# Recommendation tower: embedding gather, pairwise dot interactions, three-layer MLP

A Trainium2 kernel in raw Bass, and a series of changes to it. Each change is traced through the code, then its result is given.

GpSimd gathers embedding rows into the `rows` ring, SP and ACT fetch three row sets singly, and PE transposes each fetch but the last into one of two `xt_ps` banks; the last is split between `xt_ps` and `hot_ps`. DVE copies the fetches in pairs to `xt` and, after the first block, `last_xt`, with ACT taking half of the last fetch, and PE multiplies every group with itself into one of three `gram_ps` slots. Rows of four small tables come from one-hot matmuls in `hot_ps`, which ACT copies out and places beside the gathered rows. DVE and ACT copy finished parts of `gram_ps` to `z`, and PE runs the MLP by blocks, the last block in four sets whose partial sums are added through `sums` and `adder`. Counting semaphores such as `transposed`, `xt_ready`, `gram_done`, `z_dve`, `z_act` and `set_copied` order the engines.

## The inputs

The reference program's inputs, by name, type and shape:

~~~text
dense_ctx: float32 [512, 16]
ids: int32 [512, 32]
tbl_0: float32 [12500, 256]
tbl_1: float32 [1000, 256]
tbl_2: float32 [1000, 256]
tbl_3: float32 [1250, 256]
tbl_4: float32 [12500, 256]
tbl_5: float32 [12500, 256]
tbl_6: float32 [12500, 256]
tbl_7: float32 [1000, 256]
tbl_8: float32 [12500, 256]
tbl_9: float32 [1000, 256]
tbl_10: float32 [1250, 256]
tbl_11: float32 [1250, 256]
tbl_12: float32 [1000, 256]
tbl_13: float32 [1250, 256]
tbl_14: float32 [1000, 256]
tbl_15: float32 [1000, 256]
tbl_16: float32 [12500, 256]
tbl_17: float32 [1250, 256]
tbl_18: float32 [12500, 256]
tbl_19: float32 [1250, 256]
tbl_20: float32 [12500, 256]
tbl_21: float32 [1250, 256]
tbl_22: float32 [1250, 256]
tbl_23: float32 [1000, 256]
tbl_24: float32 [1000, 256]
tbl_25: float32 [1250, 256]
tbl_26: float32 [1250, 256]
tbl_27: float32 [1250, 256]
tbl_28: float32 [1250, 256]
tbl_29: float32 [1250, 256]
tbl_30: float32 [1000, 256]
tbl_31: float32 [1000, 256]
W_top1: float32 [512, 512]
b_top1: float32 [512]
W_top2: float32 [512, 256]
b_top2: float32 [256]
W_top3: float32 [256, 1]
~~~

## The kernel

This version passes the check below.

~~~python
from contextlib import ExitStack
import concourse.bass as bass
from concourse import mybir
F32 = mybir.dt.float32
I32 = mybir.dt.int32
U8 = mybir.dt.uint8
ALU = mybir.AluOpType
ACT = mybir.ActivationFunctionType
P = 128
FIELDS = 32
QUADS = P // FIELDS
BATCH = 512
DIM = 256
CHUNKS = DIM // P
GROUPS = BATCH // QUADS
SLOTS = FIELDS // QUADS
H1 = 512
H2 = 256
N1 = H1 // P
N2 = H2 // P
DENSE = 16
ROW_BYTES = DIM * 4
BLOCK = 128
BLOCKS = BATCH // BLOCK
BLOCK_GROUPS = BLOCK // QUADS
HOTS = (0, 4, 4, 2)
HOT = max(HOTS)
HOT_CHUNKS = 8
HOT_BATCH = BATCH - BLOCK
UNIT = tuple((l, b) for b in range(BLOCKS - 1) for l in range(HOT - HOTS[b + 1], HOT))
UNITS = len(UNIT)
UNIT_STEPS = HOT_CHUNKS * CHUNKS
MASKS = 3
COLD = tuple(FIELDS - hot for hot in HOTS)
OWN = tuple(QUADS * cold for cold in COLD)
BLOCK_FETCHES = tuple(BLOCK_GROUPS - hot for hot in HOTS)
FIRST_FETCH = tuple(sum(BLOCK_FETCHES[:b]) for b in range(BLOCKS))
FETCHES = sum(BLOCK_FETCHES)
PAIRS = FETCHES // 2
RING = 24
PARTS = tuple((BLOCK_GROUPS * b + first, BLOCK_GROUPS * b + end) for b in range(BLOCKS)
              for first, end in (((0, 16), (16, 32)) if b < BLOCKS - 1 else
                                 ((0, 8), (8, 16), (16, 24), (24, 32))))
SET = 32
SETS = BLOCK // SET
FIRST_SET = len(PARTS) - SETS
HALF = FIELDS // 2
FOURS = HALF // QUADS
PACKED = FOURS + 1
ALONE = ((3, 15, 0), (2, 11, 60))
MOVED = ((1, 7, 20, 0), (0, 3, 24, 1))
DENSE_ALONE = 104
MOVES = len(ALONE) + len(MOVED)
SINGLE = (43, 83, 109)
SP_ROWS = 320
ACT_ROWS = P * len(SINGLE) - SP_ROWS
ACT_ROW_PAIRS = range(10, 42)
LOAD = 32
GATHERED = tuple(n for n in range(FETCHES) if n not in SINGLE)
FIRST_IDLE_PASSES = (26, 36)
SET_AT = {52: 0, 55: 1}
SUM_AT = {56: 0, 57: 1}
def block_of(fetch):
    return max(b for b in range(BLOCKS) if fetch >= FIRST_FETCH[b])
def group_of(fetch):
    b = block_of(fetch)
    return BLOCK_GROUPS * b + fetch - FIRST_FETCH[b]
def groups_by(pair):
    fetch = 2 * pair + 2
    return group_of(fetch) if fetch < FETCHES else GROUPS
def last_pair(b):
    return (FIRST_FETCH[b] + BLOCK_FETCHES[b]) // 2 - 1
def dots_by_pair():
    at = {}
    for part, (_, end) in enumerate(PARTS[:-1]):
        ready = next(pair for pair in range(PAIRS) if groups_by(pair) >= end)
        if part >= FIRST_SET:
            first, pieces = ready + 1, ((0, 4), (4, 8))
        elif end == BLOCK_GROUPS * (BLOCKS - 1):
            first, pieces = ready + 2, ((0, 4), (4, 8))
        else:
            first, pieces = ready + 2, ((0, 2), (2, 4), (4, 6), (6, 8))
        for i, piece in enumerate(pieces):
            at.setdefault(first + i, []).append((part, piece))
    return at
DOTS_AT = dots_by_pair()
MOVE_AT = {**{21 + n: ((0, n),) for n in range(MOVES)}, **{35 + n: ((1, n),) for n in range(MOVES)},
           47: ((2, 0), (2, 1)), 48: ((2, 2), (2, 3))}
def mlp_stages():
    at = {}
    for n in range(2 * N1):
        at.setdefault(26 + n, []).append(("h1", 0, n // 2, n % 2, 2))
    for m in range(N2):
        at.setdefault(35 + m, []).append(("h2", 0, m))
    at.setdefault(38, []).append(("y", 0))
    for n in range(N1):
        at.setdefault(40 + n, []).append(("h1", 1, n // 2, n % 2, 2))
    for m in range(2, N1):
        at.setdefault(42 + m, []).append(("h1", 1, m, 0, 1))
    for m in range(N2):
        at.setdefault(47, []).append(("h2", 1, m))
    at.setdefault(49, []).append(("y", 1))
    for m in range(N1):
        at.setdefault(49 + m, []).append(("h1", 2, m, 0, 1))
    for m in range(N2):
        at.setdefault(54, []).append(("h2", 2, m))
    at.setdefault(55, []).append(("y", 2))
    return at
MLP_AT = mlp_stages()
def lookups_by_pair():
    at = {}
    pair = 1
    for unit in range(UNITS):
        first = 0
        for steps in (5, 5, 6) if unit in (0, 1, 2, 7) else (3, 3, 3, 3, 4) if unit > 7 else (4, 4, 4, 4):
            at[pair] = (unit, first, first + steps)
            first += steps
            pair += 1
    return at
LOOKUP_AT = lookups_by_pair()
UNIT_END = {unit: pair for pair, (unit, _, end) in LOOKUP_AT.items() if end == UNIT_STEPS}
FIRST_USE = {l: min(n for n, (table, _) in enumerate(UNIT) if table == l) for l, _ in UNIT}
UNIT_START = {unit: pair for pair, (unit, first, _) in LOOKUP_AT.items() if first == 0}
LOAD_AT = {1: ("table", 1, 0), 2: ("table", 1, 1), 4: ("table", 2, 0), 5: ("table", 2, 1), 6: ("ids", 1),
           7: ("table", 3, 0), 8: ("table", 3, 1), 9: ("ids", 2),
           **{10 + n: ("w1_packed", n) for n in range(PACKED)}, 16: ("w2",),
           **{24 + n: ("w1", n) for n in range(SLOTS)}}
def tower_kernel(nc, ids, single_ids, hot_ids, hot_tables, tables, dense, w1, w1_packed, w2, vectors, y):
    with ExitStack() as ctx:
        def sb(name, shape, dt=F32):
            return ctx.enter_context(nc.sbuf_tensor(name, shape, dt))
        def psum(name, shape):
            return ctx.enter_context(nc.psum_tensor(name, shape, F32))
        def sem(name):
            return ctx.enter_context(nc.semaphore(name))
        ids_sb = sb("ids_sb", [P, 2, FETCHES], I32)
        idx = sb("idx", [P, FETCHES], I32)
        ident = sb("ident", [P, P])
        rows = sb("rows", [P, RING, DIM])
        single_sb = sb("single_sb", [1, 2, SP_ROWS + ACT_ROWS], I32)
        row_at = sb("row_at", [1, SP_ROWS + ACT_ROWS], I32)
        single_rows = sb("single_rows", [P, len(SINGLE), DIM])
        hot_ids_sb = sb("hot_ids_sb", [P, BLOCKS - 1, HOT, BLOCK], I32)
        hot_number_i = sb("hot_number_i", [P, HOT_CHUNKS], I32)
        hot_number = sb("hot_number", [P, HOT_CHUNKS])
        hot_sb = sb("hot_sb", [P, HOT, HOT_CHUNKS, DIM])
        mask = sb("mask", [P, MASKS, HOT_CHUNKS, BLOCK])
        hot_xt = sb("hot_xt", [P, CHUNKS, HOT_BATCH, HOT])
        xt = sb("xt", [P, 2, CHUNKS, 2, QUADS, FIELDS])
        last_xt = sb("last_xt", [P, BLOCKS - 1, CHUNKS, HOT, QUADS, FIELDS])
        z = sb("z", [P, SLOTS, BATCH])
        z_alone = sb("z_alone", [P, BATCH - BLOCK])
        w1_sb = sb("w1_sb", [P, SLOTS, H1])
        w1_packed_sb = sb("w1_packed_sb", [P, PACKED, H1])
        w2_sb = sb("w2_sb", [P, N1, H2])
        vec_sb = sb("vec_sb", [P, N1 + 2 * N2])
        h1 = sb("h1", [P, N1, BLOCK])
        sums = sb("sums", [P, SETS, H1])
        adder = sb("adder", [P, SET])
        h2 = sb("h2", [P, N2, BLOCK])
        y_row = sb("y_row", [1, BATCH])
        single_u8 = single_rows[:].bitcast(U8)
        tables_u8 = tables.rearrange("r d -> (r d)").bitcast(U8)
        b1 = vec_sb[:, 0:N1]
        b2 = vec_sb[:, N1:N1 + N2]
        w3 = vec_sb[:, N1 + N2:N1 + 2 * N2]
        xt_ps = psum("xt_ps", [P, 2, CHUNKS, 2, P])
        gram_ps = psum("gram_ps", [P, 3, 16, FIELDS])
        hot_ps = psum("hot_ps", [P, 4, BLOCK])
        act_ps = psum("act_ps", [P, 4, BLOCK])
        dve_ps = psum("dve_ps", [P, 4, BLOCK])
        h1_ps = [act_ps[:, 0, :], dve_ps[:, 0, :], act_ps[:, 1, :], dve_ps[:, 1, :]]
        h2_ps = [act_ps[:, 2, :], dve_ps[:, 2, :]]
        y_ps = dve_ps[0:1, 3, :]
        hot_bank = hot_ps[:].rearrange("p a b -> p (a b)")
        last_ps = [xt_ps[:, PAIRS % 2, 0, 0, :], hot_ps[:, 0, :]]
        last_shared_ps = [xt_ps[:, PAIRS % 2, 0:1, 0:1, OWN[-1]:P], hot_ps[:, 0:1, OWN[-1]:P].unsqueeze(1)]
        last_banks = [gram_ps[:, n].rearrange("p a b -> p (a b)")[:, 0:H1 // 2]
                      for n in ((len(PARTS) - 2) % 3, (len(PARTS) - 3) % 3)]
        ids_loaded = sem("ids_loaded")
        single_loaded = sem("single_loaded")
        hot_ids_loaded = [sem(f"hot_ids_loaded_{n}") for n in range(BLOCKS - 1)]
        hot_loaded = [[sem(f"hot_loaded_{l}_{n}") for n in range(2)] for l in range(HOT)]
        dense_loaded = sem("dense_loaded")
        w1_loaded = sem("w1_loaded")
        w1_packed_loaded = sem("w1_packed_loaded")
        z_zeroed = sem("z_zeroed")
        dense_alone_loaded = sem("dense_alone_loaded")
        moved = [sem(f"moved_{b}") for b in range(BLOCKS - 1)]
        w2_loaded = sem("w2_loaded")
        vec_loaded = sem("vec_loaded")
        idx_ready = sem("idx_ready")
        row_summed = sem("row_summed")
        row_at_ready = sem("row_at_ready")
        ident_zeroed = sem("ident_zeroed")
        ident_ready = sem("ident_ready")
        numbered = sem("numbered")
        number_ready = sem("number_ready")
        mask_ready = sem("mask_ready")
        looked_up = sem("looked_up")
        hot_copied = sem("hot_copied")
        rows_landed = [sem(f"rows_landed_{n}") for n in range(RING)]
        single_landed = [sem(f"single_landed_{n}") for n in range(len(SINGLE))]
        transposed = sem("transposed")
        xt_ready = sem("xt_ready")
        xt_last_dve = sem("xt_last_dve")
        xt_last_act = sem("xt_last_act")
        hot_placed = sem("hot_placed")
        hot_placed_last = sem("hot_placed_last")
        gram_done = sem("gram_done")
        adder_ready = sem("adder_ready")
        set_done = sem("set_done")
        set_copied = sem("set_copied")
        last_set_done = sem("last_set_done")
        last_set_act = sem("last_set_act")
        last_set_dve = sem("last_set_dve")
        z_dve = sem("z_dve")
        z_act = sem("z_act")
        h1_done = sem("h1_done")
        h1_act = sem("h1_act")
        h1_dve = sem("h1_dve")
        h2_done = sem("h2_done")
        h2_act = sem("h2_act")
        h2_dve = sem("h2_dve")
        y_done = sem("y_done")
        y_copied = sem("y_copied")
        y_stored = sem("y_stored")
        z_by_quad = z[:].rearrange("p s (g q) -> p q g s", q=QUADS)
        def copy_dots(copy, quads, part, piece):
            first, end = PARTS[part]
            for q, jq in [(q, jq) for q in quads for jq in range(QUADS)][piece[0]:piece[1]]:
                if first < BLOCK_GROUPS * (BLOCKS - 1):
                    last = copy(
                        z_by_quad[FIELDS * jq:FIELDS * (jq + 1), q, first:end, :].rearrange(
                            "p g (h s) -> p g h s", s=FOURS),
                        gram_ps[FIELDS * q:FIELDS * (q + 1), part % 3, 0:end - first, :].rearrange(
                            "p g (h j s) -> p j g h s", j=QUADS, s=FOURS)[:, jq])
                    continue
                lo = 1 if jq == 0 else 0
                last = copy(
                    z_by_quad[FIELDS * jq:FIELDS * (jq + 1), q, first:end, lo:SLOTS],
                    gram_ps[FIELDS * q:FIELDS * (q + 1), part % 3, 0:end - first, SLOTS * jq + lo:SLOTS * (jq + 1)])
            return last
        def copy_own(copy, pair, places):
            bank = pair % 2
            if block_of(2 * pair) == 0:
                return copy(xt[:, bank, :, places].rearrange("p k l q f -> p (k l q f)"),
                            xt_ps[:, bank, :, places].rearrange("p k l r -> p (k l r)"))
            b = block_of(2 * pair)
            return copy(xt[:, bank, :, places].rearrange("p k l q f -> p (k l) q f")[:, :, :, 0:COLD[b]],
                        xt_ps[:, bank, :, places, 0:OWN[b]].rearrange("p k l (q f) -> p (k l) q f", q=QUADS))
        def copy_shared(copy, fetch, ps, chunks, count):
            b = block_of(fetch)
            field = fetch - FIRST_FETCH[b]
            to = last_xt[:, b - 1, chunks, 0:HOTS[b]].rearrange("p k g q f -> p k (g q) f")
            return copy(to[:, :, :, field:field + count].rearrange("p k s f -> p k f s"), ps)
        def place_hot(copy, pair):
            s = QUADS * group_of(2 * pair) - BLOCK
            b = block_of(2 * pair)
            return copy(xt[:, pair % 2].rearrange("p k l q f -> p k (l q) f")[:, :, :, COLD[b]:FIELDS],
                        hot_xt[:, :, s:s + 2 * QUADS, HOT - HOTS[b]:HOT])
        def place_hot_last(copy, b):
            s = BLOCK * b - QUADS * HOTS[b]
            return copy(last_xt[:, b - 1, :, 0:HOTS[b]].rearrange("p k g q f -> p k (g q) f")[:, :, :, COLD[b]:FIELDS],
                        hot_xt[:, :, s:s + QUADS * HOTS[b], HOT - HOTS[b]:HOT])
        def fetch_rows(engine, kind, lo, hi):
            _, starts = nc.values_load_multi_w_load_instructions(
                row_at[:, lo:hi], engines=[kind], min_val=0, max_val=(tables.shape[0] - 1) * ROW_BYTES,
                skip_runtime_bounds_check_because="each DMA checks its own address against the table's end")
            for n, start in enumerate(starts):
                at, p = divmod(lo + n, P)
                yield engine.dma_start(single_u8[p:p + 1, at, :], tables_u8[bass.ds(start, ROW_BYTES)]
                                       ).then_inc(single_landed[at], 16)
        block = ctx.enter_context(nc.Block())
        @block.sync
        def _(sp):
            sp.dma_start(ids_sb[:], ids).then_inc(ids_loaded, 16)
            sp.dma_start(single_sb[:], single_ids).then_inc(single_loaded, 16)
            sp.wait_ge(row_at_ready, 1)
            for lo in range(0, SP_ROWS, LOAD):
                for _ in fetch_rows(sp, mybir.EngineType.SP, lo, min(lo + LOAD, SP_ROWS)):
                    pass
            sp.wait_ge(y_copied, BLOCKS)
            sp.dma_start(y.rearrange("b o -> o b"), y_row[:]).then_inc(y_stored, 16)
            sp.wait_ge(y_stored, 16)
        @block.gpsimd
        def _(pool):
            nc.gpsimd.iota(hot_number_i[:], pattern=[[1, HOT_CHUNKS]], base=0,
                           channel_multiplier=HOT_CHUNKS).then_inc(numbered, 1)
            nc.gpsimd.memset(ident[:], 0.0).then_inc(ident_zeroed, 1)
            pool.wait_ge(ident_zeroed, 1)
            nc.gpsimd.affine_select(out=ident[:], in_=ident[:], compare_op=ALU.not_equal, fill=1.0,
                                    base=0, pattern=[[-1, P]], channel_multiplier=1).then_inc(ident_ready, 1)
            pool.wait_ge(idx_ready, 1)
            for n, fetch in enumerate(GATHERED):
                if n == RING:
                    pool.wait_ge(idx_ready, 2)
                if n >= RING:
                    pool.wait_ge(transposed, GATHERED[n - RING] + 1)
                pool.indirect_dma_start(rows[:, n % RING, :], None, tables,
                                        bass.IndirectOffsetOnAxis(idx[:, fetch:fetch + 1], 0)
                                        ).then_inc(rows_landed[n % RING], 16)
        @block.tensor
        def _(pe):
            def fetched(fetch):
                if fetch in SINGLE:
                    n = SINGLE.index(fetch)
                    pe.wait_ge(single_landed[n], 16 * P)
                    return single_rows[:, n, :]
                n = GATHERED.index(fetch)
                pe.wait_ge(rows_landed[n % RING], 16 * (n // RING + 1))
                return rows[:, n % RING, :]
            def transpose_fetch(fetch):
                x = fetched(fetch)
                for k in range(CHUNKS):
                    last = nc.tensor.transpose(xt_ps[:, fetch // 2 % 2, k, fetch % 2, :], x[:, P * k:P * (k + 1)],
                                               ident[:])
                last.then_inc(transposed, 1)
            def gram_group(g, group_xt):
                part = max(n for n in range(len(PARTS)) if g >= PARTS[n][0])
                at = g - PARTS[part][0]
                if at == 0 and part >= 3:
                    pe.wait_ge(z_dve, part - 2)
                    pe.wait_ge(z_act, part - 2)
                for k in range(CHUNKS):
                    for q in range(QUADS):
                        x = group_xt[:, k, q, :]
                        last = nc.tensor.matmul(gram_ps[FIELDS * q:FIELDS * (q + 1), part % 3, at, :],
                                                x, x, start=(k == 0), stop=(k == CHUNKS - 1))
                last.then_inc(gram_done, 1)
            def gram_fetch(fetch):
                gram_group(group_of(fetch), xt[:, fetch // 2 % 2, :, fetch % 2])
            def gram_last(b):
                pe.wait_ge(hot_placed_last, b)
                for n in range(HOTS[b]):
                    gram_group(BLOCK_GROUPS * (b + 1) - HOTS[b] + n, last_xt[:, b - 1, :, n])
            def wait_placed(pair):
                if block_of(2 * pair) > 0:
                    pe.wait_ge(hot_placed, pair - last_pair(0))
            def gram_pair(pair):
                pe.wait_ge(xt_ready, pair + 1)
                wait_placed(pair)
                for place in range(2):
                    gram_fetch(2 * pair + place)
                b = block_of(2 * pair)
                if b and pair == last_pair(b):
                    gram_last(b)
            def look_up(unit, first, end):
                l, b = UNIT[unit]
                for step in range(first, end):
                    k, c = divmod(step, HOT_CHUNKS)
                    if step == 0:
                        pe.wait_ge(mask_ready, unit + 1)
                        if unit:
                            pe.wait_ge(hot_copied, unit)
                    if unit == FIRST_USE[l] and k == 0 and c % (HOT_CHUNKS // 2) == 0:
                        pe.wait_ge(hot_loaded[l][2 * c // HOT_CHUNKS], 16)
                    last = nc.tensor.matmul(hot_ps[:, k, :], hot_sb[:, l, c, P * k:P * (k + 1)],
                                            mask[:, unit % MASKS, c, :],
                                            start=(c == 0), stop=(c == HOT_CHUNKS - 1))
                if end == UNIT_STEPS:
                    last.then_inc(looked_up, 1)
            def idle(passes):
                for _ in range(passes):
                    nc.tensor.transpose(hot_ps[:, 0, :], ident[:], ident[:])
            def h1_part(b, m, n, count):
                if n == 0:
                    if m == 0 and b:
                        pe.wait_ge(h2_act, b)
                    elif m == 1 and b:
                        pe.wait_ge(y_copied, b)
                    elif m >= 2:
                        pe.wait_ge(h1_dve if m % 2 else h1_act, 2 * b + 1)
                if n == 0 and m == 0:
                    parts = sum(end <= BLOCK_GROUPS * (b + 1) for _, end in PARTS)
                    pe.wait_ge(z_dve, parts)
                    pe.wait_ge(z_act, parts)
                    if b == 0:
                        pe.wait_ge(dense_alone_loaded, 16)
                        pe.wait_ge(w1_packed_loaded, 16 * PACKED)
                    pe.wait_ge(moved[b], 16 * MOVES)
                middle = PACKED - PACKED // count
                for s in range(middle * n, PACKED if n == count - 1 else middle):
                    samples = slice(BLOCK * b, BLOCK * (b + 1))
                    last = nc.tensor.matmul(h1_ps[m], w1_packed_sb[:, s, P * m:P * (m + 1)],
                                            z[:, FOURS + s, samples] if s < FOURS else z_alone[:, samples],
                                            start=(s == 0), stop=(s == PACKED - 1))
                if n == count - 1:
                    last.then_inc(h1_done, 1)
            def multiply_set(n, ps, features):
                if n == 0:
                    pe.wait_ge(dense_loaded, 16)
                    pe.wait_ge(w1_loaded, 16 * SLOTS)
                pe.wait_ge(z_dve, FIRST_SET + n + 1)
                pe.wait_ge(z_act, FIRST_SET + n + 1)
                first = BLOCK * (BLOCKS - 1) + SET * n
                for s in range(SLOTS):
                    q = s % QUADS
                    last = nc.tensor.matmul(ps[SET * q:SET * (q + 1), :], z[:, s, first:first + SET],
                                            w1_sb[:, s, features], start=(s < QUADS), stop=(s >= QUADS))
                return last
            def first_sets(n):
                if n:
                    pe.wait_ge(set_copied, n)
                multiply_set(n, hot_bank, slice(0, H1)).then_inc(set_done, 1)
            def add_set(n, m):
                return nc.tensor.matmul(h1_ps[m][:, SET * n:SET * (n + 1)], sums[:, n, P * m:P * (m + 1)], adder[:])
            def add_first_set(n):
                pe.wait_ge(h2_act, BLOCKS - 1)
                pe.wait_ge(y_copied, BLOCKS - 1)
                pe.wait_ge(adder_ready, 1)
                pe.wait_ge(set_copied, n + 1)
                for m in range(N1):
                    add_set(n, m)
            def h2_part(b, m):
                if b == 0:
                    pe.wait_ge(w2_loaded, 16)
                pe.wait_ge(h1_act, 2 * b + 2)
                for k in (0, 2, 1, 3):
                    if m == 0 and k % 2:
                        pe.wait_ge(h1_dve, 2 * b + k // 2 + 1)
                    last = nc.tensor.matmul(h2_ps[m], w2_sb[:, k, P * m:P * (m + 1)],
                                            h1[:, k, :], start=(k == 0), stop=(k == N1 - 1))
                last.then_inc(h2_done, 1)
            def y_all(b):
                if b == 0:
                    pe.wait_ge(vec_loaded, 16)
                pe.wait_ge(h2_dve, b + 1)
                for m in reversed(range(N2)):
                    if m == 0:
                        pe.wait_ge(h2_act, b + 1)
                    last = nc.tensor.matmul(y_ps, w3[:, m:m + 1], h2[:, m, :],
                                            start=(m == N2 - 1), stop=(m == 0))
                last.then_inc(y_done, 1)
            def mlp_at(pair):
                for kind, *what in MLP_AT.get(pair, ()):
                    if kind == "h1":
                        h1_part(*what)
                    elif kind == "h2":
                        h2_part(*what)
                    else:
                        y_all(*what)
            pe.wait_ge(ident_ready, 1)
            idle(FIRST_IDLE_PASSES[0])
            for place in range(2):
                transpose_fetch(place)
            idle(FIRST_IDLE_PASSES[1])
            for pair in range(1, PAIRS - 1):
                for place in range(2):
                    transpose_fetch(2 * pair + place)
                gram_pair(pair - 1)
                if pair in LOOKUP_AT:
                    look_up(*LOOKUP_AT[pair])
                mlp_at(pair)
                if pair in SET_AT:
                    first_sets(SET_AT[pair])
                if pair in SUM_AT:
                    add_first_set(SUM_AT[pair])
            gram_pair(PAIRS - 2)
            transpose_fetch(FETCHES - 2)
            x = fetched(FETCHES - 1)
            for k in range(CHUNKS):
                last = nc.tensor.transpose(last_ps[k], x[:, P * k:P * (k + 1)], ident[:])
            last.then_inc(transposed, 1)
            pe.wait_ge(xt_ready, PAIRS)
            wait_placed(PAIRS - 1)
            gram_fetch(FETCHES - 2)
            pe.wait_ge(xt_last_dve, 1)
            pe.wait_ge(xt_last_act, 1)
            gram_fetch(FETCHES - 1)
            gram_last(BLOCKS - 1)
            first_sets(SETS - 2)
            for n, ps in enumerate(last_banks):
                multiply_set(SETS - 1, ps, slice(H1 // 2 * n, H1 // 2 * (n + 1))).then_inc(last_set_done, 1)
            add_first_set(SETS - 2)
            pe.wait_ge(last_set_dve, 1)
            add_set(SETS - 1, 0)
            pe.wait_ge(last_set_act, 1)
            add_set(SETS - 1, 2).then_inc(h1_done, 2)
            add_set(SETS - 1, 1)
            add_set(SETS - 1, 3).then_inc(h1_done, 2)
            b = BLOCKS - 1
            for m in range(N2):
                h2_part(b, m)
            y_all(b)
        def last_own(copy, k):
            return copy(xt[:, (PAIRS - 1) % 2, k, 1, :, 0:COLD[-1]],
                        last_ps[k][:, 0:OWN[-1]].rearrange("p (q f) -> p q f", q=QUADS))
        def last_shared(copy, k):
            return copy_shared(copy, FETCHES - 1, last_shared_ps[k], slice(k, k + 1), 1)
        @block.vector
        def _(dve):
            dve.wait_ge(ids_loaded, 16)
            for lo, hi in ((0, RING + 1), (RING + 1, FETCHES)):
                nc.vector.tensor_tensor(idx[:, lo:hi], ids_sb[:, 0, lo:hi], ids_sb[:, 1, lo:hi],
                                        ALU.add).then_inc(idx_ready, 1)
            dve.wait_ge(single_loaded, 16)
            nc.vector.tensor_tensor(row_at[:], single_sb[:, 0, :], single_sb[:, 1, :],
                                    ALU.add).then_inc(row_summed, 1)
            dve.wait_ge(row_summed, 1)
            nc.vector.tensor_scalar(row_at[:], row_at[:], ROW_BYTES, None, ALU.mult).then_inc(row_at_ready, 1)
            nc.vector.memset(z_alone[:], 0.0).then_inc(z_zeroed, 1)
            dve.wait_ge(numbered, 1)
            nc.vector.tensor_copy(hot_number[:], hot_number_i[:]).then_inc(number_ready, 1)
            def make_mask(unit):
                l, b = UNIT[unit]
                if unit == 0:
                    dve.wait_ge(number_ready, 1)
                if unit == 0 or b != UNIT[unit - 1][1]:
                    dve.wait_ge(hot_ids_loaded[b], 16)
                if unit >= MASKS:
                    dve.wait_ge(looked_up, unit - MASKS + 1)
                for c in range(HOT_CHUNKS):
                    last = nc.vector.tensor_scalar(mask[:, unit % MASKS, c, :],
                                                   hot_ids_sb[:, b, l, :],
                                                   hot_number[:, c:c + 1], None, ALU.is_equal)
                last.then_inc(mask_ready, 1)
            def copy_pair(pair):
                dve.wait_ge(transposed, 2 * pair + 2)
                if block_of(2 * pair):
                    copy_shared(nc.vector.tensor_copy, 2 * pair, xt_ps[:, pair % 2, :, :, OWN[block_of(2 * pair)]:P],
                                slice(0, CHUNKS), 2)
                copy_own(nc.vector.tensor_copy, pair, slice(0, 2)).then_inc(xt_ready, 1)
            def dots(part, piece):
                dve.wait_ge(gram_done, PARTS[part][1])
                last = copy_dots(nc.vector.tensor_copy, (0, 1), part, piece)
                if piece[1] == 8:
                    last.then_inc(z_dve, 1)
            def h1_relu(b, m):
                dve.wait_ge(h1_done, N1 * b + m + 1)
                nc.vector.tensor_scalar(h1[:, m, :], h1_ps[m], b1[:, m:m + 1], 0.0,
                                        ALU.add, ALU.max).then_inc(h1_dve, 1)
            def h2_relu(b):
                dve.wait_ge(h2_done, N2 * b + 2)
                nc.vector.tensor_scalar(h2[:, 1, :], h2_ps[1], b2[:, 1:2], 0.0,
                                        ALU.add, ALU.max).then_inc(h2_dve, 1)
            def y_copy(b):
                dve.wait_ge(y_done, b + 1)
                nc.vector.tensor_copy(y_row[:, BLOCK * b:BLOCK * (b + 1)], y_ps).then_inc(y_copied, 1)
            def mlp_behind(pair):
                for kind, b, *what in MLP_AT.get(pair - 1, ()):
                    if kind == "h1" and what[0] % 2 and what[1] == what[2] - 1:
                        h1_relu(b, what[0])
                    elif kind == "h2" and what[0] == 1:
                        h2_relu(b)
                    elif kind == "y":
                        y_copy(b)
            for pair in range(PAIRS - 1):
                if pair == 2:
                    dve.wait_ge(vec_loaded, 16)
                mlp_behind(pair)
                copy_pair(pair)
                if pair == 0:
                    make_mask(0)
                    make_mask(1)
                for unit in range(2, UNITS):
                    if pair == UNIT_START[unit] - 2:
                        make_mask(unit)
                for part, piece in DOTS_AT.get(pair, ()):
                    dots(part, piece)
                if pair == UNIT_END[UNITS - 1]:
                    dve.wait_ge(ident_ready, 1)
                    for q in range(QUADS):
                        here = slice(SET * q, SET * (q + 1))
                        last = nc.vector.tensor_copy(adder[here, :], ident[here, here])
                    last.then_inc(adder_ready, 1)
            part = len(PARTS) - 1
            dve.wait_ge(transposed, FETCHES - 1)
            copy_shared(nc.vector.tensor_copy, FETCHES - 2, xt_ps[:, (PAIRS - 1) % 2, :, 0:1, OWN[-1]:P],
                        slice(0, CHUNKS), 1)
            copy_own(nc.vector.tensor_copy, PAIRS - 1, slice(0, 1)).then_inc(xt_ready, 1)
            dve.wait_ge(transposed, FETCHES)
            last_own(nc.vector.tensor_copy, 0)
            last_shared(nc.vector.tensor_copy, 0).then_inc(xt_last_dve, 1)
            dots(part, (0, 8))
            dve.wait_ge(last_set_done, 1)
            nc.vector.tensor_copy(sums[:, SETS - 1, 0:H1 // 2], last_banks[0]).then_inc(last_set_dve, 1)
            b = BLOCKS - 1
            dve.wait_ge(h1_done, N1 * BLOCKS)
            h1_relu(b, 1)
            h1_relu(b, 3)
            h2_relu(b)
            y_copy(b)
        @block.scalar
        def _(act):
            hot_by_row = hot_tables.rearrange("l (p c) d -> l p c d", c=HOT_CHUNKS)
            def load_table(l, n):
                half = slice(n * HOT_CHUNKS // 2, (n + 1) * HOT_CHUNKS // 2)
                act.dma_start(hot_sb[:, l, half, :], hot_by_row[l, :, half, :]).then_inc(hot_loaded[l][n], 16)
            def load_ids(b):
                act.dma_start(hot_ids_sb[:, b].rearrange("p l n -> p (l n)"),
                              hot_ids[b:b + 1, :].to_broadcast([P, HOT * BLOCK])
                              ).then_inc(hot_ids_loaded[b], 16)
            act.wait_ge(ids_loaded, 16)
            load_ids(0)
            act.wait_ge(rows_landed[0], 16)
            load_table(UNIT[0][0], 0)
            load_table(UNIT[0][0], 1)
            act.dma_start(vec_sb[:], vectors).then_inc(vec_loaded, 16)
            act.wait_ge(z_zeroed, 1)
            act.dma_start(z_alone[DENSE_ALONE:DENSE_ALONE + DENSE, :], dense[0:DENSE, 0:BATCH - BLOCK]).then_inc(dense_alone_loaded, 16)
            act.dma_start(z[0:FIELDS, 0, BATCH - BLOCK:BATCH], dense[:, BATCH - BLOCK:BATCH]
                          ).then_inc(dense_loaded, 16)
            def move_dots(b, n):
                if n == 0:
                    parts = sum(end <= BLOCK_GROUPS * (b + 1) for _, end in PARTS)
                    act.wait_ge(z_dve, parts)
                    act.wait_ge(z_act, parts)
                samples = slice(BLOCK * b, BLOCK * (b + 1))
                if n < len(ALONE):
                    quad, count, first = ALONE[n]
                    to = z_alone[first:first + count * FOURS, samples]
                else:
                    quad, count, first, to_quad = MOVED[n - len(ALONE)]
                    first += FIELDS * to_quad
                    to = z[first:first + count, FOURS:SLOTS, samples]
                act.dma_start(to, z[FIELDS * quad:FIELDS * quad + count, 0:FOURS, samples]).then_inc(moved[b], 16)
            def load_at(pair):
                if pair in LOAD_AT:
                    kind, *what = LOAD_AT[pair]
                    act.wait_ge(transposed, 2 * pair)
                    if kind == "table":
                        load_table(*what)
                    elif kind == "ids":
                        load_ids(*what)
                    elif kind == "w1_packed":
                        act.dma_start(w1_packed_sb[:, what[0], :], w1_packed[:, what[0], :]
                                      ).then_inc(w1_packed_loaded, 16)
                    elif kind == "w1":
                        act.dma_start(w1_sb[:, what[0], :], w1[:, what[0], :]).then_inc(w1_loaded, 16)
                    else:
                        act.dma_start(w2_sb[:], w2.rearrange("(k p) n -> p k n", p=P)).then_inc(w2_loaded, 16)
            def all_rows():
                for lo in range(SP_ROWS, SP_ROWS + ACT_ROWS, LOAD):
                    yield from fetch_rows(act, mybir.EngineType.Activation, lo,
                                          min(lo + LOAD, SP_ROWS + ACT_ROWS))
            rows_left = all_rows()
            def some_rows(pair):
                if pair in ACT_ROW_PAIRS:
                    if pair == ACT_ROW_PAIRS[0]:
                        act.wait_ge(row_at_ready, 1)
                    for _ in range(ACT_ROWS // len(ACT_ROW_PAIRS)):
                        next(rows_left)
            def copy_looked_up(unit):
                l, b = UNIT[unit]
                act.wait_ge(looked_up, unit + 1)
                nc.scalar.copy(hot_xt[:, :, BLOCK * b:BLOCK * (b + 1), l], hot_ps[:, 0:CHUNKS, :]
                               ).then_inc(hot_copied, 1)
            def copy_set(n):
                act.wait_ge(set_done, n + 1)
                nc.scalar.copy(sums[:, n, :], hot_bank).then_inc(set_copied, 1)
            def place(pair):
                if block_of(2 * pair):
                    act.wait_ge(hot_copied, sum(HOTS[:block_of(2 * pair) + 1]))
                    act.wait_ge(gram_done, groups_by(pair - 2))
                    place_hot(nc.scalar.copy, pair).then_inc(hot_placed, 1)
                    b = block_of(2 * pair)
                    if 2 * pair == FIRST_FETCH[b]:
                        place_hot_last(nc.scalar.copy, b).then_inc(hot_placed_last, 1)
            def dots(part, piece):
                act.wait_ge(gram_done, PARTS[part][1])
                last = copy_dots(nc.scalar.copy, (2, 3), part, piece)
                if piece[1] == 8:
                    last.then_inc(z_act, 1)
            def h1_relu(b, m, wait=True):
                if wait:
                    act.wait_ge(h1_done, N1 * b + m + 1)
                nc.scalar.activation(h1[:, m, :], h1_ps[m], ACT.Relu, bias=b1[:, m:m + 1]).then_inc(h1_act, 1)
            def h2_relu(b):
                act.wait_ge(h2_done, N2 * b + 1)
                nc.scalar.activation(h2[:, 0, :], h2_ps[0], ACT.Relu, bias=b2[:, 0:1]).then_inc(h2_act, 1)
            def mlp_behind(pair):
                for kind, b, *what in MLP_AT.get(pair - 1, ()):
                    if kind == "h1" and what[0] % 2 == 0 and what[1] == what[2] - 1:
                        h1_relu(b, what[0])
                    elif kind == "h2" and what[0] == 0:
                        h2_relu(b)
            for pair in range(PAIRS - 1):
                mlp_behind(pair)
                load_at(pair)
                for b, n in MOVE_AT.get(pair, ()):
                    move_dots(b, n)
                for unit in range(UNITS):
                    if UNIT_END[unit] == pair - 1:
                        copy_looked_up(unit)
                place(pair + 1)
                if pair == 2:
                    act.wait_ge(vec_loaded, 16)
                for part, piece in DOTS_AT.get(pair, ()):
                    dots(part, piece)
                if pair - 1 in SET_AT:
                    copy_set(SET_AT[pair - 1])
                some_rows(pair)
            part = len(PARTS) - 1
            act.wait_ge(transposed, FETCHES)
            last_own(nc.scalar.copy, 1)
            last_shared(nc.scalar.copy, 1).then_inc(xt_last_act, 1)
            dots(part, (0, 8))
            copy_set(SETS - 2)
            act.wait_ge(last_set_done, 2)
            nc.scalar.copy(sums[:, SETS - 1, H1 // 2:H1], last_banks[1]).then_inc(last_set_act, 1)
            b = BLOCKS - 1
            act.wait_ge(h1_done, N1 * b + N1 // 2)
            h1_relu(b, 0, False)
            h1_relu(b, 2, False)
            h2_relu(b)
def interaction_weights(w_top1, order):
    import numpy as np
    out = np.zeros((QUADS, FIELDS, SLOTS, w_top1.shape[1]), w_top1.dtype)
    number = np.zeros((FIELDS, FIELDS), np.int64)
    i, j = np.triu_indices(FIELDS, k=1)
    number[i, j] = number[j, i] = np.arange(len(i))
    out[j // SLOTS, i, j % SLOTS] = w_top1[number[order[i], order[j]]]
    out[0, :DENSE, 0] = w_top1[len(i):]
    return out.reshape(P, SLOTS, -1)
def packed_weights(w_top1, order):
    import numpy as np
    out = np.zeros((P, PACKED, w_top1.shape[1]), w_top1.dtype)
    number = np.zeros((FIELDS, FIELDS), np.int64)
    i, j = np.triu_indices(FIELDS, k=1)
    number[i, j] = number[j, i] = np.arange(len(i))
    alone = {quad: first for quad, _, first in ALONE}
    free = {quad: FIELDS * to + first for quad, _, first, to in MOVED}
    for a, b in zip(i, j):
        h, quad, s = b // HALF, b % HALF // FOURS, b % FOURS
        if h:
            at = (FIELDS * quad + a, s)
        elif quad in free:
            at = (free[quad] + a, s)
        else:
            at = (alone[quad] + FOURS * a + s, FOURS)
        out[at] = w_top1[number[order[a], order[b]]]
    out[DENSE_ALONE:DENSE_ALONE + DENSE, FOURS] = w_top1[len(i):]
    return out
def kernel(**inputs):
    import numpy as np
    import concourse.bacc as bacc
    from concourse.bass_utils import run_bass_kernel_spmd
    a = {name: np.asarray(x) for name, x in inputs.items()}
    tables = [a[f"tbl_{f}"] for f in range(FIELDS)]
    starts = np.cumsum([0] + [len(t) for t in tables[:-1]]).astype(np.int32)
    by_size = sorted(range(FIELDS), key=lambda f: len(tables[f]))
    order = np.array(sorted(by_size[HOT:]) + by_size[:HOT])
    sample = np.zeros((P, FETCHES), np.int64)
    field = np.zeros((P, FETCHES), np.int64)
    for fetch in range(FETCHES):
        b = block_of(fetch)
        width, own = COLD[b], OWN[b]
        sample[:own, fetch] = QUADS * group_of(fetch) + np.arange(own) // width
        field[:own, fetch] = order[np.arange(own) % width]
        sample[own:, fetch] = BLOCK * (b + 1) - (P - own) + np.arange(P - own)
        field[own:, fetch] = order[fetch - FIRST_FETCH[b]] if b else 0
    ids = np.stack([a["ids"][sample, field], starts[field]], axis=1)
    dense = np.zeros((FIELDS, BATCH), a["dense_ctx"].dtype)
    dense[:DENSE] = a["dense_ctx"].T
    arrays = {
        "ids": np.ascontiguousarray(ids),
        "single_ids": np.ascontiguousarray(ids[:, :, list(SINGLE)].transpose(1, 2, 0).reshape(1, 2, -1)),
        "hot_ids": np.ascontiguousarray(
            a["ids"][BLOCK:, order[FIELDS - HOT:]].reshape(BLOCKS - 1, BLOCK, HOT).transpose(0, 2, 1).reshape(BLOCKS - 1, -1)),
        "hot_tables": np.stack([np.concatenate([tables[f], np.zeros((P * HOT_CHUNKS - len(tables[f]), DIM),
                                                                    tables[f].dtype)]) for f in order[FIELDS - HOT:]]),
        "tables": np.concatenate(tables, axis=0),
        "dense": dense,
        "w1": interaction_weights(a["W_top1"], order),
        "w1_packed": packed_weights(a["W_top1"], order),
        "w2": np.ascontiguousarray(a["W_top2"]),
        "vectors": np.ascontiguousarray(np.concatenate(
            [a[n].reshape(-1, P) for n in ("b_top1", "b_top2", "W_top3")], axis=0).T),
    }
    nc = bacc.Bacc("TRN2", target_bir_lowering=False, num_devices=1)
    args = [nc.dram_tensor(name, x.shape, mybir.dt.from_np(x.dtype), kind="ExternalInput").ap()
            for name, x in arrays.items()]
    y = nc.dram_tensor("y", (BATCH, 1), F32, kind="ExternalOutput").ap()
    tower_kernel(nc, *args, y)
    run = run_bass_kernel_spmd(nc, [arrays], core_ids=[0])
    return run.results[0]["y"]
~~~

## The check

Each version is built for the chip and then run in the instruction-level simulator with its race detector on. The run must end, and the outputs must be finite and agree with the reference within bounds. A version can fail by a data race (a PSUM bank conflict among them), a semaphore race, a deadlock, NaN or inf, wrong values, a read of memory that it has not written, or a refusal by the build. The simulator fills memory that was never written with NaN and refuses most reads of bytes that still belong to an earlier tile.

## Change 1, to the kernel above

~~~diff
--- before.py
+++ after.py
@@ -36,10 +36,11 @@
 BLOCK_FETCHES = tuple(BLOCK_GROUPS - hot for hot in HOTS)
 FIRST_FETCH = tuple(sum(BLOCK_FETCHES[:b]) for b in range(BLOCKS))
 FETCHES = sum(BLOCK_FETCHES)
-PAIRS = FETCHES // 2
+PAIRS = FETCHES // 2 + 1
 RING = 24
 PARTS = tuple((BLOCK_GROUPS * b + first, BLOCK_GROUPS * b + end) for b in range(BLOCKS)
-              for first, end in (((0, 16), (16, 32)) if b < BLOCKS - 1 else
+              for first, end in (((0, 16), (16, 32)) if b < BLOCKS - 2 else
+                                 ((0, 16), (16, 24), (24, 32)) if b < BLOCKS - 1 else
                                  ((0, 8), (8, 16), (16, 24), (24, 32))))
 SET = 32
 SETS = BLOCK // SET
~~~

The change raises `PAIRS` to one more than half of `FETCHES` and splits the second half of the third block's groups into two parts. Two things are to be checked: whether the pair loops and the tail transpose, copy and multiply each fetch once, with `transposed` and `xt_ready` guarding the `xt_ps` bank just written, and whether each `gram_ps` slot is emptied before its next part.

`FETCHES` is 118, so `PAIRS` becomes 60 and DVE's `for pair in range(PAIRS - 1):` runs through pair 58, fetches 116 and 117. There `copy_pair` waits for `transposed` 118, and `copy_shared` with count 2 writes field places 28 and 29 of `last_xt`. No dots fall on pair 58, so the tail is next: `dve.wait_ge(transposed, FETCHES - 1)` asks for 117, already reached, and `copy_shared` for fetch 116 writes place 28 again. Its source is `xt_ps` bank 59 % 2 = 1, which holds pair 57. Nothing awaited between the two stores follows the first, so they race, and the second carries fetch 114's columns.

PE also repeats fetches 116 and 117. Its second multiply waits for `xt_ready` 60, which DVE raises behind the stray copy, so the copy is met first.

For `gram_ps`, part p reuses the slot of part p - 3 and waits for `z_dve` and `z_act` at p - 2. Each counter rises once per part, so the eleven parts find their slots emptied. The double write of `last_xt` decides.

Verdict: it fails with a data race.

Result: the version failed with a data race.

~~~text
RaceCondition: Single-core race (core 0)
WRITE(last_xt) without proper synchronization with prior op WRITE(last_xt) which is DVE instruction #283, but this WRITE is only synchronized with DVE instructions through #272.
Prior Instruction I-3904 : DVE TensorCopy wait:S[transposed]>=118 out=[dt.float32@last_xt_set+2076:[[3072, 128], [512, 2], [1, 2], [32, 8]]] in=[dt.float32@xt_ps_set+120:[[1024, 128], [128, 4], [1, 8]]] 
Current Instruction I-3907 : DVE TensorCopy wait:S[transposed]>=117 out=[dt.float32@last_xt_set+2076:[[3072, 128], [512, 2], [32, 8]]] in=[dt.float32@xt_ps_set+632:[[1024, 128], [256, 2], [1, 8]]] 
~~~

## Change 2, to the kernel above

~~~diff
--- before.py
+++ after.py
@@ -39,7 +39,8 @@
 PAIRS = FETCHES // 2
 RING = 24
 PARTS = tuple((BLOCK_GROUPS * b + first, BLOCK_GROUPS * b + end) for b in range(BLOCKS)
-              for first, end in (((0, 16), (16, 32)) if b < BLOCKS - 1 else
+              for first, end in (((0, 16), (16, 32)) if b < BLOCKS - 2 else
+                                 ((0, 16), (16, 24), (24, 32)) if b < BLOCKS - 1 else
                                  ((0, 8), (8, 16), (16, 24), (24, 32))))
 SET = 32
 SETS = BLOCK // SET
@@ -59,7 +60,7 @@
 GATHERED = tuple(n for n in range(FETCHES) if n not in SINGLE)
 FIRST_IDLE_PASSES = (26, 36)
 SET_AT = {52: 0, 55: 1}
-SUM_AT = {56: 0, 57: 1}
+SUM_AT = {56: 0}
 def block_of(fetch):
     return max(b for b in range(BLOCKS) if fetch >= FIRST_FETCH[b])
 def group_of(fetch):
@@ -77,6 +78,8 @@
         if part >= FIRST_SET:
             first, pieces = ready + 1, ((0, 4), (4, 8))
         elif end == BLOCK_GROUPS * (BLOCKS - 1):
+            first, pieces = ready + 2, ((0, 8),)
+        elif end == BLOCK_GROUPS * (BLOCKS - 1) - 8:
             first, pieces = ready + 2, ((0, 4), (4, 8))
         else:
             first, pieces = ready + 2, ((0, 2), (2, 4), (4, 6), (6, 8))
@@ -84,8 +87,8 @@
             at.setdefault(first + i, []).append((part, piece))
     return at
 DOTS_AT = dots_by_pair()
-MOVE_AT = {**{21 + n: ((0, n),) for n in range(MOVES)}, **{35 + n: ((1, n),) for n in range(MOVES)},
-           47: ((2, 0), (2, 1)), 48: ((2, 2), (2, 3))}
+MOVE_AT = {**{20 + n: ((0, n),) for n in range(MOVES)}, **{34 + n: ((1, n),) for n in range(MOVES)},
+           45: ((2, 0), (2, 1)), 46: ((2, 2), (2, 3))}
 def mlp_stages():
     at = {}
     for n in range(2 * N1):
@@ -99,12 +102,12 @@
         at.setdefault(42 + m, []).append(("h1", 1, m, 0, 1))
     for m in range(N2):
         at.setdefault(47, []).append(("h2", 1, m))
-    at.setdefault(49, []).append(("y", 1))
+    at.setdefault(48, []).append(("y", 1))
     for m in range(N1):
-        at.setdefault(49 + m, []).append(("h1", 2, m, 0, 1))
+        at.setdefault(48 + m, []).append(("h1", 2, m, 0, 1))
     for m in range(N2):
-        at.setdefault(54, []).append(("h2", 2, m))
-    at.setdefault(55, []).append(("y", 2))
+        at.setdefault(53, []).append(("h2", 2, m))
+    at.setdefault(54, []).append(("y", 2))
     return at
 MLP_AT = mlp_stages()
 def lookups_by_pair():
@@ -459,9 +462,11 @@
             gram_pair(PAIRS - 2)
             transpose_fetch(FETCHES - 2)
             x = fetched(FETCHES - 1)
+            pe.wait_ge(set_copied, 2)
             for k in range(CHUNKS):
                 last = nc.tensor.transpose(last_ps[k], x[:, P * k:P * (k + 1)], ident[:])
             last.then_inc(transposed, 1)
+            add_first_set(1)
             pe.wait_ge(xt_ready, PAIRS)
             wait_placed(PAIRS - 1)
             gram_fetch(FETCHES - 2)
@@ -677,9 +682,6 @@
                         h2_relu(b)
             for pair in range(PAIRS - 1):
                 mlp_behind(pair)
-                load_at(pair)
-                for b, n in MOVE_AT.get(pair, ()):
-                    move_dots(b, n)
                 for unit in range(UNITS):
                     if UNIT_END[unit] == pair - 1:
                         copy_looked_up(unit)
@@ -690,6 +692,9 @@
                     dots(part, piece)
                 if pair - 1 in SET_AT:
                     copy_set(SET_AT[pair - 1])
+                for b, n in MOVE_AT.get(pair, ()):
+                    move_dots(b, n)
+                load_at(pair)
                 some_rows(pair)
             part = len(PARTS) - 1
             act.wait_ge(transposed, FETCHES)
~~~

The change splits a part of the third block, moves some MLP stages and dot moves earlier, reorders ACT's loop, and puts the second `add_first_set` after the last transposes. Two things are to be checked: whether `z_dve`, `z_act` and `moved` can reach every awaited count without a wait cycle, and whether `hot_ps` and the `gram_ps` slots are read out before they are overwritten.

There are now 11 parts and `FIRST_SET` is 7. `DOTS_AT` holds parts 0 to 9 and the tail part 10; each engine counts at the piece ending in 8, so `z_dve` and `z_act` end at 11, the most `multiply_set` awaits. Part 6 is copied whole at pair 45. There `move_dots` waits for 7 of each: ACT's seventh comes from `dots` earlier in the same iteration, and DVE's needs `gram_done` 96 from `gram_pair(43)`, run in PE's pair 44. Pairs 20 and 34 likewise follow the last pieces of parts 1 and 3. Four moves of 16 give the awaited `16 * MOVES`. PE's `y_all(1)` at 48 needs results that `mlp_behind(48)` issues before that pair's dots. No circle forms.

`first_sets(1)` waits for `set_copied` 1, and `pe.wait_ge(set_copied, 2)` stands before the transpose into `hot_ps[:, 0, :]`; `first_sets(2)` follows `xt_last_act`. In `gram_ps`, part p waits for counts of p - 2, covering part p - 3 in its slot. `last_banks` are slots 0 and 2, whose parts 9 and 8 are covered by the wait for 11.

Verdict: it passes the check.

Result: the version passed the check.

## Change 3, on top of change 2

~~~diff
--- before.py
+++ after.py
@@ -219,6 +219,8 @@
         last_set_dve = sem("last_set_dve")
         z_dve = sem("z_dve")
         z_act = sem("z_act")
+        z_last_pool = sem("z_last_pool")
+        z_last_shared = sem("z_last_shared")
         h1_done = sem("h1_done")
         h1_act = sem("h1_act")
         h1_dve = sem("h1_dve")
@@ -303,6 +305,8 @@
                 pool.indirect_dma_start(rows[:, n % RING, :], None, tables,
                                         bass.IndirectOffsetOnAxis(idx[:, fetch:fetch + 1], 0)
                                         ).then_inc(rows_landed[n % RING], 16)
+            pool.wait_ge(gram_done, GROUPS)
+            copy_dots(nc.gpsimd.tensor_copy, (3,), len(PARTS) - 1, (0, 4)).then_inc(z_last_pool, 1)
         @block.tensor
         def _(pe):
             def fetched(fetch):
@@ -396,6 +400,8 @@
                     pe.wait_ge(w1_loaded, 16 * SLOTS)
                 pe.wait_ge(z_dve, FIRST_SET + n + 1)
                 pe.wait_ge(z_act, FIRST_SET + n + 1)
+                if n == SETS - 1:
+                    pe.wait_ge(z_last_pool, 1)
                 first = BLOCK * (BLOCKS - 1) + SET * n
                 for s in range(SLOTS):
                     q = s % QUADS
@@ -577,7 +583,9 @@
             dve.wait_ge(transposed, FETCHES)
             last_own(nc.vector.tensor_copy, 0)
             last_shared(nc.vector.tensor_copy, 0).then_inc(xt_last_dve, 1)
-            dots(part, (0, 8))
+            dve.wait_ge(gram_done, GROUPS)
+            copy_dots(nc.vector.tensor_copy, (1,), part, (0, 2)).then_inc(z_last_shared, 1)
+            copy_dots(nc.vector.tensor_copy, (0,), part, (0, 4)).then_inc(z_dve, 1)
             dve.wait_ge(last_set_done, 1)
             nc.vector.tensor_copy(sums[:, SETS - 1, 0:H1 // 2], last_banks[0]).then_inc(last_set_dve, 1)
             b = BLOCKS - 1
@@ -700,7 +708,10 @@
             act.wait_ge(transposed, FETCHES)
             last_own(nc.scalar.copy, 1)
             last_shared(nc.scalar.copy, 1).then_inc(xt_last_act, 1)
-            dots(part, (0, 8))
+            act.wait_ge(gram_done, GROUPS)
+            copy_dots(nc.scalar.copy, (2,), part, (0, 4))
+            act.wait_ge(z_last_shared, 1)
+            copy_dots(nc.scalar.copy, (1,), part, (2, 4)).then_inc(z_act, 1)
             copy_set(SETS - 2)
             act.wait_ge(last_set_done, 2)
             nc.scalar.copy(sums[:, SETS - 1, H1 // 2:H1], last_banks[1]).then_inc(last_set_act, 1)
~~~

The change divides the last part's dot copies among DVE, ACT and GpSimd, adding the semaphores `z_last_pool` and `z_last_shared`. Two things are to be checked: whether every engine given a `copy_dots` call can read `gram_ps`, and whether the three engines' pieces cover all of the last part, with DVE and ACT kept apart on quadrant 1, before `multiply_set` reads `z`.

After its gathers, GpSimd now runs `pool.wait_ge(gram_done, GROUPS)` and `copy_dots(nc.gpsimd.tensor_copy, (3,), len(PARTS) - 1, (0, 4))`. Inside `copy_dots` the second argument of `copy` is a slice of `gram_ps`, which comes from `gram_ps = psum("gram_ps", [P, 3, 16, FIELDS])`. DVE and ACT may read PSUM. The Trainium skill's page "PSUM — Partial Sum Buffer" gives GpSimd neither a read nor a write port there and says that the compiler's verifier rejects a GpSimd instruction with a PSUM operand. The four copies for quadrant 3 therefore cannot be built, whatever semaphore guards them.

The last part has 16 pieces of quadrant and `jq`. DVE takes four of quadrant 0 and two of quadrant 1, ACT four of quadrant 2 and two of quadrant 1, GpSimd four of quadrant 3: 6 + 6 + 4 = 16. ACT waits for `z_last_shared` before it reads quadrant 1, and the last `multiply_set` waits for 11 on `z_dve`, 11 on `z_act` and `z_last_pool`. Coverage and order are complete, but the build refuses the kernel at the GpSimd read.

Verdict: the build refuses it.

Result: the version was refused by the build.

~~~text
ValueError: I-1475 (InstTensorCopy): ins[0], tensor 'gram_ps', is in PSUM, which the Pool engine (nc.gpsimd) cannot read or write, and the compiler refuses it. Issue this instruction on nc.vector or nc.scalar, or give it a tensor in SBUF
  line 791, in kernel: tower_kernel(nc, *args, y)
  line 291, in tower_kernel: @block.gpsimd
  line 309, in _: copy_dots(nc.gpsimd.tensor_copy, (3,), len(PARTS) - 1, (0, 4)).then_inc(z_last_pool, 1)
  line 245, in copy_dots: last = copy(
~~~

## Change 4, to the kernel above

~~~diff
--- before.py
+++ after.py
@@ -58,8 +58,8 @@
 LOAD = 32
 GATHERED = tuple(n for n in range(FETCHES) if n not in SINGLE)
 FIRST_IDLE_PASSES = (26, 36)
+IDLE_PASSES = 6
 SET_AT = {52: 0, 55: 1}
-SUM_AT = {56: 0, 57: 1}
 def block_of(fetch):
     return max(b for b in range(BLOCKS) if fetch >= FIRST_FETCH[b])
 def group_of(fetch):
@@ -72,7 +72,7 @@
     return (FIRST_FETCH[b] + BLOCK_FETCHES[b]) // 2 - 1
 def dots_by_pair():
     at = {}
-    for part, (_, end) in enumerate(PARTS[:-1]):
+    for part, (_, end) in enumerate(PARTS[:-2]):
         ready = next(pair for pair in range(PAIRS) if groups_by(pair) >= end)
         if part >= FIRST_SET:
             first, pieces = ready + 1, ((0, 4), (4, 8))
@@ -173,8 +173,6 @@
         h2_ps = [act_ps[:, 2, :], dve_ps[:, 2, :]]
         y_ps = dve_ps[0:1, 3, :]
         hot_bank = hot_ps[:].rearrange("p a b -> p (a b)")
-        last_ps = [xt_ps[:, PAIRS % 2, 0, 0, :], hot_ps[:, 0, :]]
-        last_shared_ps = [xt_ps[:, PAIRS % 2, 0:1, 0:1, OWN[-1]:P], hot_ps[:, 0:1, OWN[-1]:P].unsqueeze(1)]
         last_banks = [gram_ps[:, n].rearrange("p a b -> p (a b)")[:, 0:H1 // 2]
                       for n in ((len(PARTS) - 2) % 3, (len(PARTS) - 3) % 3)]
         ids_loaded = sem("ids_loaded")
@@ -454,17 +452,19 @@
                 mlp_at(pair)
                 if pair in SET_AT:
                     first_sets(SET_AT[pair])
-                if pair in SUM_AT:
-                    add_first_set(SUM_AT[pair])
             gram_pair(PAIRS - 2)
+            for n in range(len(SET_AT)):
+                add_first_set(n)
             transpose_fetch(FETCHES - 2)
-            x = fetched(FETCHES - 1)
-            for k in range(CHUNKS):
-                last = nc.tensor.transpose(last_ps[k], x[:, P * k:P * (k + 1)], ident[:])
-            last.then_inc(transposed, 1)
             pe.wait_ge(xt_ready, PAIRS)
             wait_placed(PAIRS - 1)
             gram_fetch(FETCHES - 2)
+            idle(IDLE_PASSES)
+            x = fetched(FETCHES - 1)
+            for k in range(CHUNKS):
+                last = nc.tensor.transpose(xt_ps[:, k, 0, 0, :], x[:, P * k:P * (k + 1)], ident[:])
+            last.then_inc(transposed, 1)
+            idle(IDLE_PASSES)
             pe.wait_ge(xt_last_dve, 1)
             pe.wait_ge(xt_last_act, 1)
             gram_fetch(FETCHES - 1)
@@ -485,9 +485,9 @@
             y_all(b)
         def last_own(copy, k):
             return copy(xt[:, (PAIRS - 1) % 2, k, 1, :, 0:COLD[-1]],
-                        last_ps[k][:, 0:OWN[-1]].rearrange("p (q f) -> p q f", q=QUADS))
+                        xt_ps[:, k, 0, 0, 0:OWN[-1]].rearrange("p (q f) -> p q f", q=QUADS))
         def last_shared(copy, k):
-            return copy_shared(copy, FETCHES - 1, last_shared_ps[k], slice(k, k + 1), 1)
+            return copy_shared(copy, FETCHES - 1, xt_ps[:, k, 0:1, 0:1, OWN[-1]:P], slice(k, k + 1), 1)
         @block.vector
         def _(dve):
             dve.wait_ge(ids_loaded, 16)
@@ -565,10 +565,12 @@
                         last = nc.vector.tensor_copy(adder[here, :], ident[here, here])
                     last.then_inc(adder_ready, 1)
             part = len(PARTS) - 1
+            dots(part - 1, (0, 4))
             dve.wait_ge(transposed, FETCHES - 1)
             copy_shared(nc.vector.tensor_copy, FETCHES - 2, xt_ps[:, (PAIRS - 1) % 2, :, 0:1, OWN[-1]:P],
                         slice(0, CHUNKS), 1)
             copy_own(nc.vector.tensor_copy, PAIRS - 1, slice(0, 1)).then_inc(xt_ready, 1)
+            dots(part - 1, (4, 8))
             dve.wait_ge(transposed, FETCHES)
             last_own(nc.vector.tensor_copy, 0)
             last_shared(nc.vector.tensor_copy, 0).then_inc(xt_last_dve, 1)
@@ -676,7 +678,6 @@
                     elif kind == "h2" and what[0] == 0:
                         h2_relu(b)
             for pair in range(PAIRS - 1):
-                mlp_behind(pair)
                 load_at(pair)
                 for b, n in MOVE_AT.get(pair, ()):
                     move_dots(b, n)
@@ -688,10 +689,12 @@
                     act.wait_ge(vec_loaded, 16)
                 for part, piece in DOTS_AT.get(pair, ()):
                     dots(part, piece)
+                mlp_behind(pair)
                 if pair - 1 in SET_AT:
                     copy_set(SET_AT[pair - 1])
                 some_rows(pair)
             part = len(PARTS) - 1
+            dots(part - 1, (0, 8))
             act.wait_ge(transposed, FETCHES)
             last_own(nc.scalar.copy, 1)
             last_shared(nc.scalar.copy, 1).then_inc(xt_last_act, 1)
~~~

The change transposes the last fetch into both `xt_ps` banks after the preceding gram, adds idle passes, moves the second-last part's dots and the first set sums to the tail, and runs ACT's `mlp_behind` later. Two things are to be checked: whether `xt_ps` and `hot_ps` hold nothing unread when these passes overwrite them, and whether ACT's new order leaves no wait cycle with PE.

`transpose_fetch(FETCHES - 2)` puts fetch 116 in `xt_ps` bank 0. DVE reads it with `copy_shared` and then `copy_own`, which raises `xt_ready` to 59. PE passes `pe.wait_ge(xt_ready, PAIRS)`, 59, before fetch 117 goes to `xt_ps[:, k, 0, 0, :]`. Bank 1 held pair 57, and `gram_pair(57)` waited for `xt_ready` 58. DVE then reads bank 0 and ACT bank 1. For `hot_ps`, `add_first_set(1)` waits for `set_copied` 2 ahead of both `idle(IDLE_PASSES)` calls, so both sums are out; nothing reads `hot_ps` until `first_sets(SETS - 2)` rewrites it. Nothing unread is overwritten.

In ACT's pair p, `load_at`, `place(pair + 1)` and `dots` need PE's work only through `gram_pair(p - 1)`, and `mlp_behind` needs the MLP of pair p - 1. PE does all of that before `mlp_at(p)`. The tightest PE wait on ACT's `mlp_behind` is `y_all(2)` in PE's pair 55, which needs `h2_act` 3 from ACT's pair 55; ACT first needs `gram_done` 118, given by `gram_pair(54)`. The tail's part 8 needs `gram_done` 120, given by `gram_pair(55)`, and lifts both `z` counters to the 9 that `first_sets(2)` awaits. No circle closes.

Verdict: it passes the check.

Result: the version passed the check.

## Change 5, on top of change 4

~~~diff
--- before.py
+++ after.py
@@ -69,14 +69,16 @@
     fetch = 2 * pair + 2
     return group_of(fetch) if fetch < FETCHES else GROUPS
 def last_pair(b):
-    return (FIRST_FETCH[b] + BLOCK_FETCHES[b]) // 2 - 1
+    return (FIRST_FETCH[b] + BLOCK_FETCHES[b] + 1) // 2 - 1
 def dots_by_pair():
     at = {}
-    for part, (_, end) in enumerate(PARTS[:-2]):
+    for part, (_, end) in enumerate(PARTS[:-1]):
         ready = next(pair for pair in range(PAIRS) if groups_by(pair) >= end)
         if part >= FIRST_SET:
             first, pieces = ready + 1, ((0, 4), (4, 8))
         elif end == BLOCK_GROUPS * (BLOCKS - 1):
+            first, pieces = ready + 2, ((0, 8),)
+        elif end == BLOCK_GROUPS * (BLOCKS - 1) - 8:
             first, pieces = ready + 2, ((0, 4), (4, 8))
         else:
             first, pieces = ready + 2, ((0, 2), (2, 4), (4, 6), (6, 8))
@@ -546,10 +548,9 @@
                     elif kind == "y":
                         y_copy(b)
             for pair in range(PAIRS - 1):
+                copy_pair(pair)
                 if pair == 2:
                     dve.wait_ge(vec_loaded, 16)
-                mlp_behind(pair)
-                copy_pair(pair)
                 if pair == 0:
                     make_mask(0)
                     make_mask(1)
@@ -558,6 +559,7 @@
                         make_mask(unit)
                 for part, piece in DOTS_AT.get(pair, ()):
                     dots(part, piece)
+                mlp_behind(pair)
                 if pair == UNIT_END[UNITS - 1]:
                     dve.wait_ge(ident_ready, 1)
                     for q in range(QUADS):
~~~

The change schedules dots for all parts but the last in `DOTS_AT`, rounds `last_pair` up, copies the third block's final part in one piece, and runs DVE's `mlp_behind` after `dots`. Two things are to be checked: whether `z_dve` and `z_act` rise exactly once per part across loop and tail, and whether DVE's new order leaves no wait cycle with PE.

`enumerate(PARTS[:-1])` now puts part 8, groups 112 to 119, in `DOTS_AT`: piece `(0, 4)` at pair 56 and `(4, 8)` at 57. The tail still calls `dots(part - 1, (0, 4))` with `part` equal to 9. DVE thus stores the same `z` columns at pair 56 and again in the tail. Both stores wait for `gram_done` 120, met by `gram_pair(55)`, and no wait between them, `transposed` 116 included, is met by anything that follows the first store. The two writes of `z` are unordered.

Both copy the same `gram_ps` slot, so the repeat alone would leave a chip's values unchanged. The counts do harm: the tail's part 8 lifts `z_dve` and `z_act` to 10, so the last `multiply_set`, which waits for 10, can read `z` ahead of part 9. PE gets there only after `xt_last_dve`, which DVE raises behind the repeat, so the double write is met first.

DVE's later `mlp_behind` stands behind `copy_pair` and `dots`, which need PE's transposes of pair p and `gram_pair(p - 1)`. PE runs both before `mlp_at(p)`, so no circle forms.

Verdict: it fails with a data race.

Result: the version failed with a data race.

~~~text
RaceCondition: Single-core race (core 0)
WRITE(z) without proper synchronization with prior op WRITE(z) which is DVE instruction #264, but this WRITE is only synchronized with DVE instructions through #261.
Prior Instruction I-3845 : DVE TensorCopy wait:S[gram_done]>=120 out=[dt.float32@z_set+960:[[4096, 32], [4, 8], [512, 7]]] in=[dt.float32@gram_ps_set+1025:[[1536, 32], [32, 8], [1, 7]]] 
Current Instruction I-3860 : DVE TensorCopy wait:S[gram_done]>=120 out=[dt.float32@z_set+960:[[4096, 32], [4, 8], [512, 7]]] in=[dt.float32@gram_ps_set+1025:[[1536, 32], [32, 8], [1, 7]]] 
~~~

## Change 6, to the kernel above

~~~diff
--- before.py
+++ after.py
@@ -37,6 +37,7 @@
 FIRST_FETCH = tuple(sum(BLOCK_FETCHES[:b]) for b in range(BLOCKS))
 FETCHES = sum(BLOCK_FETCHES)
 PAIRS = FETCHES // 2
+LAST_BANK = PAIRS % 2
 RING = 24
 PARTS = tuple((BLOCK_GROUPS * b + first, BLOCK_GROUPS * b + end) for b in range(BLOCKS)
               for first, end in (((0, 16), (16, 32)) if b < BLOCKS - 1 else
@@ -58,6 +59,7 @@
 LOAD = 32
 GATHERED = tuple(n for n in range(FETCHES) if n not in SINGLE)
 FIRST_IDLE_PASSES = (26, 36)
+IDLE_PASSES = 4
 SET_AT = {52: 0, 55: 1}
 SUM_AT = {56: 0, 57: 1}
 def block_of(fetch):
@@ -173,8 +175,6 @@
         h2_ps = [act_ps[:, 2, :], dve_ps[:, 2, :]]
         y_ps = dve_ps[0:1, 3, :]
         hot_bank = hot_ps[:].rearrange("p a b -> p (a b)")
-        last_ps = [xt_ps[:, PAIRS % 2, 0, 0, :], hot_ps[:, 0, :]]
-        last_shared_ps = [xt_ps[:, PAIRS % 2, 0:1, 0:1, OWN[-1]:P], hot_ps[:, 0:1, OWN[-1]:P].unsqueeze(1)]
         last_banks = [gram_ps[:, n].rearrange("p a b -> p (a b)")[:, 0:H1 // 2]
                       for n in ((len(PARTS) - 2) % 3, (len(PARTS) - 3) % 3)]
         ids_loaded = sem("ids_loaded")
@@ -460,11 +460,12 @@
             transpose_fetch(FETCHES - 2)
             x = fetched(FETCHES - 1)
             for k in range(CHUNKS):
-                last = nc.tensor.transpose(last_ps[k], x[:, P * k:P * (k + 1)], ident[:])
+                last = nc.tensor.transpose(xt_ps[:, LAST_BANK, k, 1, :], x[:, P * k:P * (k + 1)], ident[:])
             last.then_inc(transposed, 1)
             pe.wait_ge(xt_ready, PAIRS)
             wait_placed(PAIRS - 1)
             gram_fetch(FETCHES - 2)
+            idle(IDLE_PASSES)
             pe.wait_ge(xt_last_dve, 1)
             pe.wait_ge(xt_last_act, 1)
             gram_fetch(FETCHES - 1)
@@ -485,9 +486,9 @@
             y_all(b)
         def last_own(copy, k):
             return copy(xt[:, (PAIRS - 1) % 2, k, 1, :, 0:COLD[-1]],
-                        last_ps[k][:, 0:OWN[-1]].rearrange("p (q f) -> p q f", q=QUADS))
+                        xt_ps[:, LAST_BANK, k, 1, 0:OWN[-1]].rearrange("p (q f) -> p q f", q=QUADS))
         def last_shared(copy, k):
-            return copy_shared(copy, FETCHES - 1, last_shared_ps[k], slice(k, k + 1), 1)
+            return copy_shared(copy, FETCHES - 1, xt_ps[:, LAST_BANK, k:k + 1, 1:2, OWN[-1]:P], slice(k, k + 1), 1)
         @block.vector
         def _(dve):
             dve.wait_ge(ids_loaded, 16)
~~~

The change sends both chunks of the last fetch's transpose to `xt_ps` bank `LAST_BANK` instead of `xt_ps` and `hot_ps`, and adds idle passes before the last gram. Two things are to be checked: whether the DVE and ACT copies of the two chunks never access one PSUM bank and quadrant together, and whether `hot_ps` holds nothing still needed when `idle` writes it.

`xt_ps` has shape `[P, 2, CHUNKS, 2, P]` in fp32, so one index of its second dimension spans 2 * 2 * 128 * 4 = 2048 bytes, exactly one PSUM bank. `LAST_BANK` is 59 % 2 = 1, and PE writes both chunks of fetch 117 to `xt_ps[:, LAST_BANK, k, 1, :]`, the same bank. DVE then waits for `transposed` 118 and reads chunk 0 through `last_own` and `last_shared`; ACT waits for the same 118 and reads chunk 1. Both span partitions 0 to 127, hence all four quadrants, and neither waits for the other: `xt_last_dve` and `xt_last_act` are awaited by PE alone.

The Trainium skill's page "PSUM — Partial Sum Buffer" forbids two engines in one bank and quadrant at once, reads against reads and disjoint columns included. The two readers collide in bank 1, and on a chip the colliding reads return wrong data.

`idle` writes `hot_ps[:, 0, :]`. PE's pair 57 runs `add_first_set(1)`, which waits for `set_copied` 2, so ACT has read both sums, and fetch 117 no longer uses that bank. That place holds; the unordered reads of `xt_ps` break the kernel.

Verdict: it fails with a data race.

Result: the version failed with a data race.

~~~text
PsumBankConflict: PSUM bank conflict (core 0): Activation READ(xt_ps) and the earlier DVE READ(xt_ps) both use PSUM bank 1, partitions 0-31, and nothing orders them: the earlier instruction is DVE instruction #278 and engine Activation is only synchronized with DVE instructions through #270. Two engines may not access one 2048-byte PSUM bank within the same 32-partition quadrant at the same time, reads included and whether or not their bytes overlap (here partitions 0-127 on DVE and 0-127 on Activation): the bank is one single-ported RAM per partition and the hardware does not arbitrate. On trn2 the NEFF runs to completion and NRT reports TRAINIUM_NC_ERROR_TYPE_PSUM_COLLISION (NRT_EXEC_COMPLETED_WITH_ERR, code 1004), a colliding read can return corrupted data and a colliding Activation or DVE write is mostly dropped; measured for every pairing of a PE write, an Activation read or write and a DVE read or write in one block, clean across quadrants and across banks. Order the two with a semaphore wait, or put them on different banks. (neuron-cc's scheduler fences such pairs, in a pass concourse does not run; Tile serializes the accesses to each PSUM bank.)
[cut]
~~~
